# A change to a kernel

A Trainium2 kernel in raw Bass. Each change is traced through the code before it is run; then its result is given, and at the end why.

## The inputs

From the reference program:

~~~python
kernel_name = 'mk_seq_postln_d2_jaxref_r8_8f603c'
~~~

The reference program's inputs, by name, type and shape:

~~~text
L0_attn_hidden_states: float32 [16, 256, 128]
L0_attn_q_a: float32 [16, 128, 64]
L0_attn_q_b: float32 [16, 64, 8]
L0_attn_k_a: float32 [16, 128, 64]
L0_attn_k_b: float32 [16, 64, 8]
L0_attn_v_w: float32 [128, 128]
L0_attn_v_b: float32 [128]
L0_attn_o_w: float32 [128, 128]
L0_attn_o_b: float32 [128]
L0_ffn_w1_w: float32 [512, 128]
L0_ffn_w1_s: float32 [512]
L0_ffn_w2_w: float32 [512, 128]
L0_ffn_w2_s: float32 [512]
L0_ffn_h1_w: float32 [512, 512]
L0_ffn_h1_s: float32 [512]
L0_ffn_h2_w: float32 [512, 512]
L0_ffn_h2_s: float32 [512]
L0_ffn_w3_w: float32 [128, 512]
L0_ffn_w3_s: float32 [128]
L1_attn_W_qkv: float32 [128, 384]
L1_attn_b_qkv: float32 [384]
L1_attn_W_out: float32 [128, 128]
L1_attn_b_out: float32 [128]
L1_ffn_gate_W: float32 [8, 128]
L1_ffn_gate_b: float32 [8]
L1_ffn_wi_W: float32 [512, 128]
L1_ffn_wi_b: float32 [512]
L1_ffn_wo_W: float32 [128, 512]
L1_ffn_wo_b: float32 [128]
L1_ffn_lora_A: float32 [8, 4, 128]
L1_ffn_lora_B: float32 [8, 512, 4]
~~~

## The kernel

This version passes the check below. Parts that the changes do not touch are left out, as marked.

~~~python
from contextlib import ExitStack
import numpy as np
import concourse.bass as bass
from concourse import mybir
F32 = mybir.dt.float32
BF16 = mybir.dt.bfloat16
ALU = mybir.AluOpType
ACT = mybir.ActivationFunctionType
AX = mybir.AxisListType.X
P = 128
D = 128
HEADS = 16
HD = D // HEADS
SEQ = 256
BATCH = 16
SEQS = 2
TOK = SEQS * SEQ
TILES = TOK // P
CHUNKS = BATCH // SEQS
QB = SEQ // P
GROUP = 4
GROUPS = HEADS // GROUP
PARTS = 3
ROWS = PARTS * PARTS * HD
ROWSM = ROWS + PARTS
HID = 512
HB = HID // P
RANK = 64
EXPERTS = 8
LORA = 4
ER = EXPERTS * LORA
EPS = 1e-5
MASKED = -3.0e38
TWO_ONES = float(np.array([0x3F803F80], np.uint32).view(np.float32)[0])
DMA = 16
COLS = ["w1_s", "w2_s", "h1_s", "h2_s", "wi_b", "q_b", "k_b"]
COL_AT = {n: sum(1 if m in ("q_b", "k_b") else HB for m in COLS[:i]) for i, n in enumerate(COLS)}
NCOLS = COL_AT["k_b"] + 1
ROWS_OF = {"v_b0": D, "o_b0": D, "w3_s": D, "v_b1": D, "o_b1": D, "gate_b": EXPERTS, "wo_b": D}
# ... lines 40 to 77 stand in the diff
    def next_chunk(self, c):
        self.c = c
        self.of = {key: (s, per, dn - 1, k) for key, (s, per, dn, k) in self.of.items()}
    def used(self, key, sem, per, dn, k):
        self.of[key] = (sem, per, dn, k)
    def wait(self, engine, key):
        if key in self.of:
# ... lines 85 to 104 stand in the diff
        def sb(name, shape, dt=F32):
            return ctx.enter_context(nc.sbuf_tensor(name, shape, dt))
        def ps(name, shape):
# ... lines 108 to 110 left out
        ps_s1 = ps("ps_s1", [P, 2, 512])
        ps_s2 = ps("ps_s2", [P, 2, 512])
        ps_o = ps("ps_o", [P, 512])
        ps_m = ps("ps_m", [P, 512])
        ps_f = ps("ps_f", [P, 2, 512])
        wqb = sb("wqb", [RANK, HEADS, 2, HD])
        wq = {s: sb(f"wq{s}", [P, 2, D]) for s in (A0, A1)}
        wv = {s: sb(f"wv{s}", [P, D]) for s in (A0, A1)}
        wo = {s: sb(f"wo{s}", [P, D]) for s in (A0, A1)}
        w12 = sb("w12", [P, 2, HID])
        wh = sb("wh", [P, 2, HB, HID])
        w3 = sb("w3", [P, HB, D])
# ... lines 123 to 128 left out
        half_s = sb("half_s", [P, HB])
# ... lines 130 to 137 left out
        def col(name, i=0):
            return cols[:, COL_AT[name] + i:COL_AT[name] + i + 1]
        def row(name):
            return rows[:, ROW_AT[name]:ROW_AT[name] + ROWS_OF[name]]
        x = {s: sb(f"x{s}", [P, TILES, D]) for s in (A0, F0, A1, F1)}
        x["out"] = sb("xout", [P, TILES, D])
        xt = {s: sb(f"xt{s}", [P, TOK]) for s in (A0, F0, A1, F1)}
        resid = {s: sb(f"resid{s}", [P, TILES, D]) for s in (A0, A1, F1)}
        resid[F0] = x[F0]
        into = {A0: F0, F0: A1, A1: F1, F1: "out"}
        ln_sum = sb("ln_sum", [P, TILES, D])
# ... lines 149 to 152 left out
        split = sb("split", [P, 2, PARTS, TOK], BF16)
        rest = sb("rest", [P, 2, TOK])
        qrow = {s: sb(f"qrow{s}", [P, HEADS, TOK], BF16) for s in (A0, A1)}
        krow = {s: sb(f"krow{s}", [P, HEADS, TOK], BF16) for s in (A0, A1)}
        v = {s: sb(f"v{s}", [P, TILES, HEADS, 32]) for s in (A0, A1)}
        top = {s: sb(f"top{s}", [P, SEQS, QB, HEADS]) for s in (A0, A1)}
        tsplit = sb("tsplit", [HEADS, SEQS, PARTS, SEQ], BF16)
        trest = sb("trest", [HEADS, SEQ])
        prob = sb("prob", [P, 2, GROUP, QB * SEQ])
# ... lines 162 to 165 left out
        hid = sb("hid", [P, HB, TOK])
        gel = sb("gel", [P, HB, TOK])
# ... lines 168 to 181 left out
        loaded = sem("loaded")
# ... lines 183 to 186 left out
        part1 = per_stage("part1")
# ... lines 188 to 190 left out
        s1_full = per_stage("s1_full")
        maxed = per_stage("maxed")
# ... lines 193 to 195 left out
        s2_full = per_stage("s2_full")
        exped = per_stage("exped")
        causal = sem("causal")
        pv_full = per_stage("pv_full")
# ... lines 200 to 204 left out
        out_full = per_stage("out_full", range(4))
        ln = per_stage("ln", range(4))
        rstd = per_stage("rstd", range(4))
        biased = per_stage("biased", (A0, A1, F1))
        xt_full = per_stage("xt_full", range(3))
        xt_done = per_stage("xt_done", range(3))
        gate_full = sem("gate_full")
        tanhed = sem("tanhed")
        gated = sem("gated")
        hid_full = sem("hid_full")
        hid_done = sem("hid_done")
        gelued = sem("gelued")
        route_full = sem("route_full")
        routed = sem("routed")
        lora_full = sem("lora_full")
# ... lines 220 to 226 stand in the diff
        block = ctx.enter_context(nc.Block())
        @block.sync
        def _(sp):
            sp.dma_start(wqa, d_in["qk_a"]).then_inc(weights0, DMA)
            sp.dma_start(wqb[:], d_in["qk_b"]).then_inc(weights0, DMA)
            def load(s, dn, n):
                if not isinstance(n, int) or n:
                    sp.wait_ge(proj_full[A0], 3 * n)
# ... lines 235 to 242 stand in the diff
                            r = (i * PARTS + j) * HD
                            src = split[:, side, (i, j)[side], :]
                            sp.dma_start(dst[r:r + HD, :, :], src).then_inc(spread[s], DMA)
            def maxima(s, dn, n, b):
                sp.wait_ge(tparts[s], 8 * n + 4 * b + 4)
                for i in range(PARTS):
                    sp.dma_start(qrow[s][ROWS + i:ROWS + i + 1, :, b * SEQ:(b + 1) * SEQ],
                                 tsplit[:, b, i, :]).then_inc(trows[s], DMA)
# ... lines 251 to 257 stand in the diff
            nc.gpsimd.memset(ident[:], 0.0)
            nc.gpsimd.memset(above[:], 0.0)
            nc.gpsimd.memset(minus_half[:], -0.5)
            nc.gpsimd.iota(ranks[:], pattern=[[1, EXPERTS]], base=-EXPERTS, channel_multiplier=0,
                           allow_small_or_imprecise_dtypes=True)
            for s in (A0, A1):
                nc.gpsimd.memset(v[s][:].rearrange("p t h c -> p (t h c)"), 1.0 if s == A0 else float(np.sqrt(D)))
# ... lines 265 to 267 left out
                                    base=0, pattern=[[-1, P]], channel_multiplier=1)
            nc.gpsimd.affine_select(out=identb[:], in_=identb[:], compare_op=ALU.not_equal, fill=1.0,
                                    base=0, pattern=[[-1, P]], channel_multiplier=1)
# ... lines 271 to 297 stand in the diff
                    diag = prob[:, j % 2].rearrange("p h (k q) -> p h k q", k=2)[:, :, :, 0:P]
# ... lines 299 to 305 stand in the diff
                              (wh[:], "wh"), (w3raw, "w3"), (wq[A1][:], "qk_w1"), (wv[A1][:], "v_w1"),
                              (wo[A1][:], "o_w1"), (wi[:], "wi"), (wgl[:], "gl"), (wlb[:], "lb"), (wout[:], "wo")):
                act.dma_start(dst, d_in[name]).then_inc(weights, DMA)
# ... lines 309 to 328 stand in the diff
            def merge(s, dn, n):
                act.wait_ge(yt_full[s], 1 * n + 1)
                nc.scalar.activation(yt[:], ps_m[:], ACT.Copy).then_inc(yt_done[s], 1)
            def turn(s, dn, n):
# ... lines 333 to 341 stand in the diff
            def lora(s, dn, n):
                act.wait_ge(lora_full, 1 * n + 1)
                nc.scalar.activation(lowt[:], ps_f[0:ER, 1, :], ACT.Copy).then_inc(lora_done, 1)
# ... lines 345 to 351 stand in the diff
            for s in (A0, A1):
                nc.vector.memset(krow[s][64:96, :, :].rearrange("p h t -> p (h t)").bitcast(F32), TWO_ONES)
            dve.wait_ge(folded, 1)
            nc.vector.tensor_copy(wq[A0][:].rearrange("p a c -> p (a c)"), ps_m[:, 0:2 * D]).then_inc(wready, 1)
            dve.wait_ge(weights, NWEIGHTS)
            nc.vector.tensor_scalar(half_s[:], cols[:, COL_AT["w1_s"]:COL_AT["w1_s"] + HB], 0.5, None, ALU.mult).then_inc(wready, 1)
            dve.wait_ge(wready, 2)
            nc.vector.tensor_tensor(gate_s[:], half_s[:], cols[:, COL_AT["w2_s"]:COL_AT["w2_s"] + HB], ALU.mult).then_inc(wready, 1)
# ... lines 360 to 370 stand in the diff
                    nc.vector.tensor_copy(split[:, side, 1, :], r).then_inc(parts[s], 1)
# ... lines 372 to 397 stand in the diff
                dve.wait_ge(top_full[s], 2 * n + b + 1)
                nc.vector.tensor_copy(t[:, 0, :], src).then_inc(tparts[s], 1)
                dve.wait_ge(tparts[s], 8 * n + 4 * b + 1)
                nc.vector.tensor_tensor(trest[:], src, t[:, 0, :], ALU.subtract).then_inc(tparts[s], 1)
# ... lines 402 to 405 left out
            def outputs(s, dn, n, b, qb):
                i = QB * b + qb
                src = ps_m[:].rearrange("p (h c) -> p h c", c=32)
                dve.wait_ge(ot_full[s], 4 * n + i + 1)
                nc.vector.reciprocal(recip[:], src[:, :, HD]).then_inc(scaled[s], 1)
                dve.wait_ge(scaled[s], 8 * n + 2 * i + 1)
# ... lines 412 to 420 stand in the diff
                    dve.wait_ge(biased[s], 1 * n + 1)
                nc.vector.tensor_tensor(ln_sum[:], src.rearrange("p (t d) -> p t d", t=TILES), resid[s][:],
                                        ALU.add).then_inc(ln[s], 1)
                dve.wait_ge(ln[s], 5 * n + 1)
                for t in range(TILES):
                    done = nc.vector.bn_stats(ln_parts[:, t, :], ln_sum[:, t, :])
                done.then_inc(ln[s], 1)
                dve.wait_ge(ln[s], 5 * n + 2)
                nc.vector.memset(dve_carrier[:, s:s + 1], 0.0)
                for t in range(TILES):
                    done = nc.vector.bn_aggr(ln_stat[s][:, t, :], ln_parts[:, t, :])
# ... lines 432 to 437 stand in the diff
                for t in range(TILES):
# ... lines 439 to 453 stand in the diff
            def route(s, dn, n):
                src = ps_f[:, 0, 0:TILES * (EXPERTS + ER)].rearrange("p (t c) -> p t c", t=TILES)
                wide = [P, TILES, EXPERTS]
                def step(k, ins):
                    ins.then_inc(routed, 1)
                    dve.wait_ge(routed, 7 * n + k)
                dve.wait_ge(route_full, 1 * n + 1)
                step(1, nc.vector.tensor_tensor(logit[:], src[:, :, 0:EXPERTS], row("gate_b").unsqueeze(1).to_broadcast(wide), ALU.add))
                step(2, nc.vector.tensor_reduce(out=best[:], in_=logit[:], axis=AX, op=ALU.max))
                step(3, nc.vector.tensor_tensor(pick[:], logit[:], best[:].unsqueeze(2).to_broadcast(wide), ALU.is_ge))
                step(4, nc.vector.tensor_tensor(pick[:], pick[:], ranks[:].unsqueeze(1).to_broadcast(wide), ALU.mult))
                step(5, nc.vector.tensor_reduce(out=first[:], in_=pick[:], axis=AX, op=ALU.min))
                step(6, nc.vector.tensor_tensor(pick[:], pick[:], first[:].unsqueeze(2).to_broadcast(wide), ALU.is_equal))
                nc.vector.tensor_tensor(low[:].rearrange("p t (e r) -> p t e r", r=LORA),
# ... lines 468 to 475 stand in the diff
            for side in range(2):
                for h in range(HEADS):
                    at = ps_m[:, side * D:(side + 1) * D].rearrange("p (c h) -> p c h", h=HEADS)[:, :, h]
                    done = nc.tensor.matmul(at, wqa[:, h, side, :], wqb[:, h, side, :], start=True, stop=True)
# ... lines 480 to 531 stand in the diff
                for qb in range(QB):
# ... lines 533 to 552 stand in the diff
                else:
                    pe.wait_ge(exped[s], S2 * n + HEADS * b + GROUP * (j + 1))
                if b == 0 and j == 0:
                    pe.wait_ge(v_done[s], 1 * n + 1)
                last.wait(pe, "o")
                for kb in range(QB):
                    q0 = P * kb if s == A0 else 0
                    for g in range(GROUP):
                        done = nc.tensor.matmul(ps_o[32 * g:32 * g + 32, q0:SEQ], v[s][:, QB * b + kb, GROUP * j + g, :],
                                                prob[:, j % 2, g, kb * SEQ:(kb + 1) * SEQ - q0],
                                                start=kb == 0, stop=kb == QB - 1, skip_group_check=True)
                done.then_inc(pv_full[s], 1)
                last.used("o", o_done[s], SEQS * GROUPS, dn, GROUPS * b + j + 1)
            def outputs(s, dn, n, b, qb):
                if qb == 0:
                    pe.wait_ge(o_done[s], SEQS * GROUPS * n + GROUPS * (b + 1))
                last.wait(pe, "m")
                for j in range(GROUPS):
                    done = nc.tensor.transpose(ps_m[:, j * P:(j + 1) * P], osum[:, b, j, qb * P:(qb + 1) * P], ident[:])
                done.then_inc(ot_full[s], 1)
                last.used("m", scaled[s], 8, dn, 2 * (QB * b + qb) + 2)
            def merge(s, dn, n):
                pe.wait_ge(scaled[s], 8 * n + 8)
                last.wait(pe, "m")
                for t in range(TILES):
                    done = nc.tensor.transpose(ps_m[:, t * P:(t + 1) * P], y[:, t, :], ident[:])
                done.then_inc(yt_full[s], 1)
                last.used("m", yt_done[s], 1, dn, 1)
            def project(s, dn, n):
                pe.wait_ge(yt_done[s], 1 * n + 1)
                last.wait(pe, "m")
                for t in range(TILES):
                    done = nc.tensor.matmul(ps_m[:, t * D:(t + 1) * D], yt[:, t * P:(t + 1) * P], wo[s][:],
                                            start=True, stop=True)
                done.then_inc(out_full[s], 1)
                last.used("m", ln[s], 5, dn, 1)
            def turn(s, dn, n):
                key, bank = (("f", 1), ps_f[:, 1, :]) if s == F0 else ("m", ps_m[:])
                pe.wait_ge(ln[s], 5 * n + 5)
                last.wait(pe, key)
                for t in range(TILES):
# ... lines 594 to 620 stand in the diff
                wide = EXPERTS + ER
                for t in range(TILES):
                    done = nc.tensor.matmul(ps_f[:, 0, t * wide:(t + 1) * wide], xt[F1][:, t * P:(t + 1) * P], wgl[:],
                                            start=True, stop=True)
                done.then_inc(route_full, 1)
                last.used(("f", 0), routed, 7, dn, 7)
            def lora(s, dn, n):
                pe.wait_ge(routed, 7 * n + 7)
                last.wait(pe, ("f", 1))
                for t in range(TILES):
                    done = nc.tensor.transpose(ps_f[0:ER, 1, t * P:(t + 1) * P], low[:, t, :], ident[:])
                done.then_inc(lora_full, 1)
                last.used(("f", 1), lora_done, 1, dn, 1)
            def expert(s, dn, n, m):
                if m == 0:
                    pe.wait_ge(lora_done, 1 * n + 1)
                last.wait(pe, ("f", m % 2))
                nc.tensor.matmul(ps_f[:, m % 2, :], wi[:, m * P:(m + 1) * P], xt[F1][:], start=True, stop=False)
# ... lines 639 to 659 stand in the diff
    from concourse.bass_utils import run_bass_kernel_spmd
    a = {k: np.asarray(t) for k, t in inputs.items()}
    x = a["L0_attn_hidden_states"].reshape(BATCH * SEQ, D)
    def by_dim(w):
        return w.reshape(*w.shape[:-1], HEADS, HD).swapaxes(-1, -2).reshape(w.shape)
# ... lines 665 to 669 left out
    lay = {
        "x": x,
        "xt": x.T,
        "qk_a": np.stack([a["L0_attn_q_a"], a["L0_attn_k_a"]]).transpose(3, 1, 0, 2),
        "qk_b": np.stack([a["L0_attn_q_b"], a["L0_attn_k_b"]]).transpose(2, 1, 0, 3),
        "v_w0": a["L0_attn_v_w"].T,
        "o_w0": a["L0_attn_o_w"].T,
        "w12": np.stack([a["L0_ffn_w1_w"].T, a["L0_ffn_w2_w"].T], axis=1),
        "wh": np.stack([blocks(a["L0_ffn_h1_w"].T), blocks(a["L0_ffn_h2_w"].T)], axis=1),
# ... lines 679 to 701 left out
~~~

## The check

Each version is built for the chip and then run in the instruction-level simulator with its race detector on. The run must end, and the outputs must be finite and agree with the reference within bounds. A version can fail by a data race, a semaphore race, a deadlock, NaN or inf, wrong values, a read of memory that it has not written, or a refusal by the build. The simulator fills memory that was never written with NaN and refuses most reads of bytes that still belong to an earlier tile.

## Change 1, to the kernel above

~~~diff
--- before.py
+++ after.py
@@ -40,38 +40,52 @@
 ROW_AT = {n: sum(list(ROWS_OF.values())[:i]) for i, n in enumerate(ROWS_OF)}
 NROW = sum(ROWS_OF.values())
 A0, F0, A1, F1 = range(4)
-def part_x():
-    a, nxt, f = (A1, -1), (A0, 1), (F0, 0)
-    return [
-        ("pass1", *a, 0, 0), ("merge", A0, 0), ("pass1", *a, 0, 1), ("project", A0, 0), ("norm", A0, 0),
-        ("pass1", *a, 0, 2), ("turn", A0, 0), ("pass1", *a, 0, 3), ("maxima", *a, 0),
-        ("gated", *f, 0), ("pass1", *a, 1, 0), ("gated", *f, 1), ("pass1", *a, 1, 1), ("gated", *f, 2),
-        ("gated", *f, 3),
-        ("pass2", *a, 0, 0), ("hidden", *f, 0, 0), ("pass1", *a, 1, 2),
-        ("pass2", *a, 0, 1), ("values", *a, 0, 0), ("hidden", *f, 0, 1), ("pass1", *a, 1, 3),
-        ("pass2", *a, 0, 2), ("values", *a, 0, 1), ("maxima", *a, 1), ("hidden", *f, 0, 2),
-        ("qkv", *nxt), ("pass2", *a, 0, 3), ("values", *a, 0, 2), ("hidden", *f, 0, 3),
-        ("pass2", *a, 1, 0), ("values", *a, 0, 3), ("gelu", *f, 0), ("pass2", *a, 1, 1), ("values", *a, 1, 0),
-        ("outputs", *a, 0, 0), ("hidden", *f, 1, 0), ("outputs", *a, 0, 1), ("hidden", *f, 1, 1),
-        ("pass2", *a, 1, 2), ("values", *a, 1, 1), ("hidden", *f, 1, 2), ("pass2", *a, 1, 3),
-        ("values", *a, 1, 2), ("hidden", *f, 1, 3), ("values", *a, 1, 3), ("gelu", *f, 1),
-        ("outputs", *a, 1, 0), ("outputs", *a, 1, 1), ("down", *f), ("norm", *f),
-    ]
-def part_y():
-    a, nxt, f = (A0, 1), (A1, 0), (F1, -1)
-    return [
-        ("pass1", *a, 0, 0), ("merge", A1, -1), ("turn", F0, 0), ("pass1", *a, 0, 1), ("project", A1, -1),
-        ("norm", A1, -1), ("pass1", *a, 0, 2), ("turn", A1, -1), ("pass1", *a, 0, 3), ("maxima", *a, 0),
-        ("load", A0, 2), ("route", *f), ("pass1", *a, 1, 0), ("pass1", *a, 1, 1), ("lora", *f), ("expert", *f, 0),
-        ("pass2", *a, 0, 0), ("pass1", *a, 1, 2), ("expert", *f, 1),
-        ("pass2", *a, 0, 1), ("values", *a, 0, 0), ("expert", *f, 2), ("pass1", *a, 1, 3),
-        ("pass2", *a, 0, 2), ("values", *a, 0, 1), ("maxima", *a, 1), ("expert", *f, 3),
-        ("qkv", *nxt), ("pass2", *a, 0, 3), ("values", *a, 0, 2), ("down", *f), ("norm", *f),
-        ("pass2", *a, 1, 0), ("values", *a, 0, 3), ("pass2", *a, 1, 1), ("values", *a, 1, 0),
-        ("outputs", *a, 0, 0), ("pass2", *a, 1, 2), ("values", *a, 1, 1), ("outputs", *a, 0, 1),
-        ("pass2", *a, 1, 3), ("values", *a, 1, 2), ("store", *f), ("values", *a, 1, 3),
-        ("outputs", *a, 1, 0), ("outputs", *a, 1, 1),
-    ]
+BANKS1 = {A0: 3, A1: 4}
+def evenly(start, end, steps):
+    return [(start + (end - start) * (i + 0.5) / len(steps), step) for i, step in enumerate(steps)]
+def pass1(stage, dn, b):
+    return [("pass1", stage, dn, b, j, u) for j in range(GROUPS) for u in range(BANKS1[stage])]
+def pass2(stage, dn, b):
+    steps = []
+    for j in range(GROUPS):
+        for g in range(GROUP):
+            steps.append(("pass2", stage, dn, b, j, g))
+            if j and g == 1:
+                steps.append(("values", stage, dn, b, j - 1))
+    return steps
+def hidden(layer, dn):
+    return [("hidden", F0, dn, layer, m, k) for m in range(HB) for k in range(HB)]
+def order():
+    at = []
+    at += evenly(0.0, 1.0, pass2(A1, -1, 0)) + evenly(0.0, 0.72, pass1(A1, -1, 1)) + [(0.78, ("maxima", A1, -1, 1))]
+    at += [(0.0, ("load", A0, 1)), (0.06, ("values", A0, 0, 1, GROUPS - 1)), (0.09, ("outputs", A0, 0, 1, 0)),
+           (0.12, ("outputs", A0, 0, 1, 1)), (0.15, ("merge", A0, 0)), (0.19, ("project", A0, 0)), (0.22, ("sum", A0, 0)),
+           (0.28, ("norm", A0, 0)), (0.32, ("turn", A0, 0)),
+           (0.40, ("resid", A0, 1)), (0.40, ("qkv", A0, 1, 0)), (0.44, ("split", A0, 1, 0)), (0.50, ("qkv", A0, 1, 1)),
+           (0.54, ("split", A0, 1, 1)), (0.60, ("qkv", A0, 1, 2)), (0.62, ("split", A0, 1, 2))]
+    at += evenly(0.0, 0.12, [("expert", F1, -2, m) for m in range(HB)])
+    at += evenly(0.13, 0.28, [("down", F1, -2, t) for t in range(TILES)])
+    at += [(0.33, ("sum", F1, -2)), (0.36, ("norm", F1, -2)), (0.6, ("store", F1, -2))]
+    at += evenly(0.36, 0.68, [("gated", F0, 0, m, side) for m in range(HB) for side in range(2)])
+    at += evenly(0.70, 1.30, hidden(0, 0)) + [(1.33, ("gelu", F0, 0, 0))]
+    at += evenly(1.0, 2.0, pass2(A1, -1, 1)) + evenly(1.0, 1.72, pass1(A0, 1, 0)) + [(1.78, ("maxima", A0, 1, 0))]
+    at += [(1.06, ("values", A1, -1, 0, GROUPS - 1)), (1.12, ("outputs", A1, -1, 0, 0)), (1.2, ("outputs", A1, -1, 0, 1))]
+    at += evenly(1.48, 2.1, hidden(1, 0)) + [(2.14, ("gelu", F0, 0, 1))]
+    at += evenly(2.0, 3.0, pass2(A0, 1, 0)) + evenly(2.0, 2.66, pass1(A0, 1, 1)) + [(2.72, ("maxima", A0, 1, 1))]
+    at += [(2.06, ("values", A1, -1, 1, GROUPS - 1)), (2.10, ("outputs", A1, -1, 1, 0)), (2.14, ("outputs", A1, -1, 1, 1)),
+           (2.19, ("merge", A1, -1)), (2.24, ("project", A1, -1)), (2.28, ("sum", A1, -1)), (2.36, ("norm", A1, -1)),
+           (2.42, ("turn", A1, -1))]
+    at += evenly(2.28, 2.5, [("down", F0, 0, t) for t in range(TILES)])
+    at += [(2.52, ("sum", F0, 0)), (2.62, ("norm", F0, 0)), (2.66, ("turn", F0, 0)), (2.70, ("resid", A1, 0)),
+           (2.76, ("qkv", A1, 0, 0)), (2.80, ("split", A1, 0, 0)), (2.86, ("qkv", A1, 0, 1)),
+           (2.90, ("split", A1, 0, 1)), (2.96, ("qkv", A1, 0, 2)), (2.98, ("split", A1, 0, 2))]
+    at += evenly(3.0, 4.0, pass2(A0, 1, 1)) + evenly(3.3, 3.76, pass1(A1, 0, 0)) + [(3.82, ("maxima", A1, 0, 0))]
+    at += [(3.06, ("values", A0, 1, 0, GROUPS - 1)), (3.12, ("outputs", A0, 1, 0, 0)), (3.2, ("outputs", A0, 1, 0, 1)),
+           (3.1, ("resid", F1, -1)), (3.1, ("route", F1, -1)), (3.4, ("lora", F1, -1))]
+    return [step for _, step in sorted(at, key=lambda t: t[0])]
+ORDER = order()
+BEHIND = max(-step[2] for step in ORDER)
+AHEAD = max(step[2] for step in ORDER)
 class Last:
     def __init__(self):
         self.c, self.of = 0, {}
@@ -85,20 +99,22 @@
             sem, per, dn, k = self.of[key]
             engine.wait_ge(sem, per * (self.c + dn) + k)
 def walk(engine, steps, last=None):
-    def chunk(c, present):
+    def round_(c, present):
         if last:
             last.next_chunk(c)
-        for name, stage, dn, *args in part_x() + part_y():
+        for name, stage, dn, *args in ORDER:
             if name in steps and present(dn):
                 steps[name](stage, dn, c + dn, *args)
-    for c in range(-2, 2):
-        chunk(c, lambda dn: 0 <= c + dn < CHUNKS)
+    def some(c):
+        round_(c, lambda dn: 0 <= c + dn < CHUNKS)
+    for c in range(-AHEAD, BEHIND + 1):
+        some(c)
     before = dict(last.of) if last else None
-    with engine.Fori(2, CHUNKS - 2) as c:
-        chunk(c, lambda dn: True)
+    with engine.Fori(BEHIND + 1, CHUNKS - AHEAD) as c:
+        round_(c, lambda dn: True)
         assert not last or before == last.of, (before, last.of)
-    for c in range(CHUNKS - 2, CHUNKS + 1):
-        chunk(c, lambda dn: 0 <= c + dn < CHUNKS)
+    for c in range(CHUNKS - AHEAD, CHUNKS + BEHIND):
+        some(c)
 def build(nc, d_in, out):
     ctx = ExitStack()
     with ctx:
@@ -220,7 +236,7 @@
         lora_done = sem("lora_done")
         exp_full = sem("exp_full")
         relued = sem("relued")
-        S1 = {A0: SEQS * GROUPS * 3, A1: SEQS * GROUPS * 4}
+        S1 = {s: SEQS * GROUPS * BANKS1[s] for s in BANKS1}
         NSPREAD = 2 * PARTS * PARTS * DMA
         S2 = SEQS * HEADS
         NWEIGHTS = 14 * DMA
@@ -235,8 +251,9 @@
                     sp.wait_ge(biased[A0], 1 * n)
                 sp.dma_start(xt[A0][:], d_in["xt"][:, bass.ts(n, TOK)]).then_inc(loaded, DMA)
                 sp.dma_start(x[A0][:], d_in["x"][bass.ts(n, TOK), :].rearrange("(t p) d -> p t d", p=P)).then_inc(loaded, DMA)
-            def qkv(s, dn, n):
-                for side, dst in ((0, qrow[s]), (1, krow[s])):
+            def spread_rows(s, dn, n, side):
+                if side < 2:
+                    dst = (qrow, krow)[side][s]
                     sp.wait_ge(parts[s], 6 * n + 3 * side + 3)
                     for i in range(PARTS):
                         for j in range(PARTS):
@@ -251,7 +268,7 @@
             def store(s, dn, n):
                 sp.wait_ge(ln[F1], 5 * n + 5)
                 sp.dma_start(out[bass.ts(n, TOK), :].rearrange("(t p) d -> p t d", p=P), x["out"][:]).then_inc(stored, DMA)
-            walk(sp, dict(load=load, qkv=qkv, maxima=maxima, store=store))
+            walk(sp, dict(load=load, split=spread_rows, maxima=maxima, store=store))
             sp.wait_ge(stored, CHUNKS * DMA)
         @block.gpsimd
         def _(pool):
@@ -271,27 +288,23 @@
             nc.gpsimd.affine_select(out=above[:], in_=above[:], compare_op=ALU.is_ge, fill=MASKED,
                                     base=0, pattern=[[-1, P]], channel_multiplier=1).then_inc(made, 1)
             pool.wait_ge(weights, NWEIGHTS)
-            def residual(s, n, bias):
-                nc.gpsimd.tensor_tensor(resid[s][:], x[s][:], row(bias).unsqueeze(1).to_broadcast([P, TILES, D]),
-                                        ALU.add).then_inc(biased[s], 1)
-            def qkv(s, dn, n):
+            def add_bias(s, dn, n):
                 if s == A0:
                     pool.wait_ge(loaded, 2 * DMA * n + 2 * DMA)
+                elif s == A1:
+                    pool.wait_ge(ln[F0], 5 * n + 5)
                 else:
-                    pool.wait_ge(ln[F0], 5 * n + 5)
+                    pool.wait_ge(ln[A1], 5 * n + 5)
                 if not isinstance(n, int) or n:
                     pool.wait_ge(ln[s], 5 * n - 4)
-                residual(s, n, "o_b0" if s == A0 else "o_b1")
-            def route(s, dn, n):
-                pool.wait_ge(ln[A1], 5 * n + 5)
-                if not isinstance(n, int) or n:
-                    pool.wait_ge(ln[F1], 5 * n - 4)
-                residual(F1, n, "wo_b")
-            def norm(s, dn, n):
+                bias = row({A0: "o_b0", A1: "o_b1", F1: "wo_b"}[s])
+                nc.gpsimd.tensor_tensor(resid[s][:], x[s][:], bias.unsqueeze(1).to_broadcast([P, TILES, D]),
+                                        ALU.add).then_inc(biased[s], 1)
+            def deviation(s, dn, n):
                 pool.wait_ge(ln[s], 5 * n + 4)
                 nc.gpsimd.tensor_tensor(ln_rstd[s][:], ln_var[s][:], minus_half[:], ALU.pow).then_inc(rstd[s], 1)
-            def pass2(s, dn, n, b, j):
-                if s == A0:
+            def mask(s, dn, n, b, j, g):
+                if s == A0 and g == GROUP - 1:
                     pool.wait_ge(exped[A0], S2 * n + HEADS * b + GROUP * (j + 1))
                     k = GROUPS * b + j
                     nc.gpsimd.tensor_tensor(pool_carrier[:, k:k + 1], minus_half[:, 0:1], minus_half[:, 0:1], ALU.add)
@@ -299,7 +312,7 @@
                     nc.gpsimd.affine_select(out=diag, in_=diag, compare_op=ALU.is_ge, fill=0.0, base=0,
                                             pattern=[[0, GROUP], [0, QB], [1, P]],
                                             channel_multiplier=-1).then_inc(causal, 1)
-            walk(pool, dict(qkv=qkv, route=route, norm=norm, pass2=pass2))
+            walk(pool, dict(resid=add_bias, sum=deviation, pass2=mask))
         @block.scalar
         def _(act):
             for dst, name in ((wv[A0][:], "v_w0"), (wo[A0][:], "o_w0"), (cols[:], "cols"), (w12[:], "w12"),
@@ -309,20 +322,19 @@
             act.dma_start(rows[:], d_in["rows"].partition_broadcast(P)).then_inc(weights, DMA)
             act.wait_ge(wready, 5)
             last = Last()
-            def qkv(s, dn, n):
-                for side, bias in ((0, "q_b"), (1, "k_b")):
+            def qkv(s, dn, n, side):
+                if side < 2:
                     act.wait_ge(proj_full[s], 3 * n + side + 1)
                     nc.scalar.activation(split[:, side, 0, :], ps_m[:], ACT.Identity,
-                                         bias=0.0 if s == A0 else col(bias)).then_inc(part1[s], 1)
-            def pass2(s, dn, n, b, j):
+                                         bias=0.0 if s == A0 else col(("q_b", "k_b")[side])).then_inc(part1[s], 1)
+            def pass2(s, dn, n, b, j, g):
                 wide = SEQ + P if s == A0 else QB * SEQ
-                last.wait(act, ("prob", j % 2))
-                for g in range(GROUP):
-                    k = HEADS * b + GROUP * j + g
-                    act.wait_ge(s2_full[s], S2 * n + k + 1)
-                    nc.scalar.activation(prob[:, j % 2, g, 0:wide], ps_s2[:, g % 2, 0:wide], ACT.Exp,
-                                         scale=1.0 / float(np.sqrt(np.float32(HD))) if s == A0 else 1.0).then_inc(exped[s], 1)
-                last.used(("prob", j % 2), pv_full[s], SEQS * GROUPS, dn, GROUPS * b + j + 1)
+                if g == 0:
+                    last.wait(act, ("prob", j % 2))
+                    last.used(("prob", j % 2), pv_full[s], SEQS * GROUPS, dn, GROUPS * b + j + 1)
+                act.wait_ge(s2_full[s], S2 * n + HEADS * b + GROUP * j + g + 1)
+                nc.scalar.activation(prob[:, j % 2, g, 0:wide], ps_s2[:, g % 2, 0:wide], ACT.Exp,
+                                     scale=1.0 / float(np.sqrt(np.float32(HD))) if s == A0 else 1.0).then_inc(exped[s], 1)
             def values(s, dn, n, b, j):
                 act.wait_ge(pv_full[s], SEQS * GROUPS * n + GROUPS * b + j + 1)
                 nc.scalar.activation(osum[:, b, j, :], ps_o[:, 0:SEQ], ACT.Copy).then_inc(o_done[s], 1)
@@ -333,9 +345,10 @@
                 act.wait_ge(xt_full[s], 1 * n + 1)
                 src = ps_f[:, 1, :] if s == F0 else ps_m[:]
                 nc.scalar.activation(xt[into[s]][:], src, ACT.Copy).then_inc(xt_done[s], 1)
-            def gated_(s, dn, n, m):
-                act.wait_ge(gate_full, 2 * HB * n + 2 * m + 1)
-                nc.scalar.activation(hid[:, m, :], ps_f[:, 0, :], ACT.Tanh, scale=half_s[:, m:m + 1]).then_inc(tanhed, 1)
+            def tanh(s, dn, n, m, side):
+                if side == 0:
+                    act.wait_ge(gate_full, 2 * HB * n + 2 * m + 1)
+                    nc.scalar.activation(hid[:, m, :], ps_f[:, 0, :], ACT.Tanh, scale=half_s[:, m:m + 1]).then_inc(tanhed, 1)
             def gelu(s, dn, n, layer):
                 act.wait_ge(hid_done, 2 * HB * n + HB * (layer + 1))
                 nc.scalar.activation(hidden_of[layer][:], hidden_of[layer][:], ACT.Gelu).then_inc(gelued, 1)
@@ -345,7 +358,7 @@
             def expert(s, dn, n, m):
                 act.wait_ge(exp_full, HB * n + m + 1)
                 nc.scalar.activation(hid[:, m, :], ps_f[:, m % 2, :], ACT.Relu, bias=col("wi_b", m)).then_inc(relued, 1)
-            walk(act, dict(qkv=qkv, pass2=pass2, values=values, merge=merge, turn=turn, gated=gated_, gelu=gelu,
+            walk(act, dict(qkv=qkv, pass2=pass2, values=values, merge=merge, turn=turn, gated=tanh, gelu=gelu,
                            lora=lora, expert=expert), last)
         @block.vector
         def _(dve):
@@ -360,11 +373,12 @@
             nc.vector.tensor_tensor(w3[:], w3raw, row("w3_s").unsqueeze(1).to_broadcast([P, HB, D]), ALU.mult).then_inc(wready, 1)
             dve.wait_ge(made, 2)
             nc.vector.memset(recip[:], 0.0).then_inc(wready, 1)
-            def qkv(s, dn, n):
-                for side, bias in ((0, "q_b"), (1, "k_b")):
+            last = Last()
+            def split_(s, dn, n, side):
+                if side < 2:
                     r = rest[:, side, :]
                     dve.wait_ge(part1[s], 2 * n + side + 1)
-                    nc.vector.scalar_tensor_tensor(out=r, in0=ps_m[:], scalar=0.0 if s == A0 else col(bias),
+                    nc.vector.scalar_tensor_tensor(out=r, in0=ps_m[:], scalar=0.0 if s == A0 else col(("q_b", "k_b")[side]),
                                                    in1=split[:, side, 0, :], op0=ALU.add,
                                                    op1=ALU.subtract).then_inc(parts[s], 1)
                     dve.wait_ge(parts[s], 6 * n + 3 * side + 1)
@@ -372,26 +386,25 @@
                     dve.wait_ge(parts[s], 6 * n + 3 * side + 2)
                     nc.vector.tensor_tensor(split[:, side, 2, :], r, split[:, side, 1, :],
                                             ALU.subtract).then_inc(parts[s], 1)
+                    return
                 dve.wait_ge(proj_full[s], 3 * n + 3)
                 bias = row("v_b0" if s == A0 else "v_b1").rearrange("p (h c) -> p h c", c=HD)
                 for t in range(TILES):
                     done = nc.vector.tensor_tensor(v[s][:, t, :, 0:HD], ps_m[:, t * D:(t + 1) * D].rearrange("p (h c) -> p h c", c=HD),
                                                    bias, ALU.add)
                 done.then_inc(v_done[s], 1)
-            def pass1(s, dn, n, b, j):
-                units = S1[s] // (SEQS * GROUPS)
-                for u in range(units):
-                    k = (GROUPS * b + j) * units + u
-                    dve.wait_ge(s1_full[s], S1[s] * n + k + 1)
-                    bank = ps_s1[:, k % 2, :]
-                    h = GROUP * j
-                    if s == A0 and u == 0:
-                        dst, src = top[s][:, b, 0, h:h + 4], bank.rearrange("p (h k) -> p h k", h=4)
-                    else:
-                        qb, pair = (1, u - 1) if s == A0 else (u % 2, u // 2)
-                        dst = top[s][:, b, qb, h + 2 * pair:h + 2 * pair + 2]
-                        src = bank.rearrange("p (h k) -> p h k", h=2)
-                    nc.vector.tensor_reduce(out=dst, in_=src, axis=AX, op=ALU.max, negate=True).then_inc(maxed[s], 1)
+            def pass1(s, dn, n, b, j, u):
+                k = (GROUPS * b + j) * BANKS1[s] + u
+                dve.wait_ge(s1_full[s], S1[s] * n + k + 1)
+                bank = ps_s1[:, k % 2, :]
+                h = GROUP * j
+                if s == A0 and u == 0:
+                    dst, src = top[s][:, b, 0, h:h + 4], bank.rearrange("p (h k) -> p h k", h=4)
+                else:
+                    qb, pair = (1, u - 1) if s == A0 else (u % 2, u // 2)
+                    dst = top[s][:, b, qb, h + 2 * pair:h + 2 * pair + 2]
+                    src = bank.rearrange("p (h k) -> p h k", h=2)
+                nc.vector.tensor_reduce(out=dst, in_=src, axis=AX, op=ALU.max, negate=True).then_inc(maxed[s], 1)
             def maxima(s, dn, n, b):
                 src = ps_m[0:HEADS, 0:SEQ]
                 t = tsplit[:, b]
@@ -412,9 +425,11 @@
                 nc.vector.tensor_tensor(y[:, i, :].rearrange("p (h c) -> p h c", c=HD), src[:, :, 0:HD],
                                         recip[:].unsqueeze(2).to_broadcast([P, HEADS, HD]),
                                         ALU.mult).then_inc(scaled[s], 1)
-            def norm(s, dn, n):
+            def sum_(s, dn, n):
                 src = ps_m[:] if s in (A0, A1) else ps_f[:, 0, :]
                 dve.wait_ge(out_full[s], 1 * n + 1)
+                last.wait(dve, "ln_sum")
+                last.used("ln_sum", ln[s], 5, dn, 5)
                 if s == F0:
                     dve.wait_ge(ln[A0], 5 * n + 5)
                 else:
@@ -432,6 +447,7 @@
                 done.then_inc(ln[s], 1)
                 dve.wait_ge(ln[s], 5 * n + 3)
                 nc.vector.tensor_scalar(ln_var[s][:], ln_stat[s][:, :, 1], EPS, None, ALU.add).then_inc(ln[s], 1)
+            def norm(s, dn, n):
                 dve.wait_ge(rstd[s], 1 * n + 1)
                 if s == F1 and (not isinstance(n, int) or n):
                     dve.wait_ge(stored, DMA * n)
@@ -439,15 +455,19 @@
                     done = nc.vector.tensor_scalar(x[into[s]][:, t, :], ln_sum[:, t, :], ln_stat[s][:, t, 0:1],
                                                    ln_rstd[s][:, t:t + 1], ALU.subtract, ALU.mult)
                 done.then_inc(ln[s], 1)
-            def gated_(s, dn, n, m):
-                dve.wait_ge(tanhed, HB * n + m + 1)
-                nc.vector.scalar_tensor_tensor(out=hid[:, m, :], in0=hid[:, m, :], scalar=1.0, in1=ps_f[:, 0, :],
-                                               op0=ALU.add, op1=ALU.mult).then_inc(gated, 1)
+            def gate(s, dn, n, m, side):
+                if side == 0:
+                    dve.wait_ge(tanhed, HB * n + m + 1)
+                    nc.vector.scalar_tensor_tensor(out=hid[:, m, :], in0=hid[:, m, :], scalar=1.0, in1=ps_f[:, 0, :],
+                                                   op0=ALU.add, op1=ALU.mult).then_inc(gated, 1)
+                    return
                 dve.wait_ge(gate_full, 2 * HB * n + 2 * m + 2)
                 dve.wait_ge(gated, 2 * HB * n + 2 * m + 1)
                 nc.vector.scalar_tensor_tensor(out=hid[:, m, :], in0=ps_f[:, 1, :], scalar=gate_s[:, m:m + 1],
                                                in1=hid[:, m, :], op0=ALU.mult, op1=ALU.mult).then_inc(gated, 1)
-            def hidden(s, dn, n, layer, m):
+            def hidden(s, dn, n, layer, m, k):
+                if k < HB - 1:
+                    return
                 dve.wait_ge(hid_full, 2 * HB * n + HB * layer + m + 1)
                 nc.vector.tensor_scalar(hidden_of[layer][:, m, :], ps_f[:, m % 2, :], col(("h1_s", "h2_s")[layer], m), None,
                                         ALU.mult).then_inc(hid_done, 1)
@@ -468,8 +488,8 @@
                                         src[:, :, EXPERTS:].rearrange("p t (e r) -> p t e r", r=LORA),
                                         pick[:].unsqueeze(3).to_broadcast([P, TILES, EXPERTS, LORA]),
                                         ALU.mult).then_inc(routed, 1)
-            walk(dve, dict(qkv=qkv, pass1=pass1, maxima=maxima, outputs=outputs, norm=norm, gated=gated_,
-                           hidden=hidden, route=route))
+            walk(dve, dict(split=split_, pass1=pass1, maxima=maxima, outputs=outputs, sum=sum_, norm=norm, gated=gate,
+                           hidden=hidden, route=route), last)
         @block.tensor
         def _(pe):
             pe.wait_ge(weights0, 2 * DMA)
@@ -480,52 +500,51 @@
             done.then_inc(folded, 1)
             pe.wait_ge(wready, 5)
             last = Last()
-            def qkv(s, dn, n):
-                if s == A0:
-                    pe.wait_ge(loaded, 2 * DMA * n + 2 * DMA)
-                else:
-                    pe.wait_ge(xt_done[F0], 1 * n + 1)
-                for side in range(2):
-                    last.wait(pe, "m")
+            def qkv(s, dn, n, side):
+                if side == 0:
+                    if s == A0:
+                        pe.wait_ge(loaded, 2 * DMA * n + 2 * DMA)
+                    else:
+                        pe.wait_ge(xt_done[F0], 1 * n + 1)
+                last.wait(pe, "m")
+                if side < 2:
                     nc.tensor.matmul(ps_m[:], wq[s][:, side, :], xt[s][:], start=True, stop=True).then_inc(proj_full[s], 1)
                     last.used("m", parts[s], 6, dn, 3 * side + 1)
-                last.wait(pe, "m")
+                    return
                 for t in range(TILES):
                     done = nc.tensor.matmul(ps_m[:, t * D:(t + 1) * D], xt[s][:, t * P:(t + 1) * P], wv[s][:],
                                             start=True, stop=True)
                 done.then_inc(proj_full[s], 1)
                 last.used("m", v_done[s], 1, dn, 1)
-            def pass1(s, dn, n, b, j):
-                if b == 0 and j == 0:
+            def pass1(s, dn, n, b, j, u):
+                if b == 0 and j == 0 and u == 0:
                     pe.wait_ge(spread[s], NSPREAD * n + NSPREAD)
-                units = S1[s] // (SEQS * GROUPS)
                 def keys(h, blocks):
                     return krow[s][0:ROWS, h, b * SEQ:b * SEQ + blocks * P]
                 def queries(h, qb):
                     return qrow[s][0:ROWS, h, b * SEQ + qb * P:b * SEQ + (qb + 1) * P]
                 def mask(at):
                     return nc.tensor.matmul(at, identb[:], above[:], start=False, stop=True, skip_group_check=True)
-                for u in range(units):
-                    k = (GROUPS * b + j) * units + u
-                    bank = ps_s1[:, k % 2, :]
-                    last.wait(pe, ("s1", k % 2))
-                    if s == A0 and u == 0:
-                        for g in range(GROUP):
-                            at = bank[:, g * P:(g + 1) * P]
-                            nc.tensor.matmul(at, queries(GROUP * j + g, 0), keys(GROUP * j + g, 1), start=True, stop=False,
-                                             skip_group_check=True)
-                            done = mask(at)
-                    else:
-                        qb, pair = (1, u - 1) if s == A0 else (u % 2, u // 2)
-                        for g in range(2):
-                            h = GROUP * j + 2 * pair + g
-                            at = bank[:, g * SEQ:(g + 1) * SEQ]
-                            done = nc.tensor.matmul(at, queries(h, qb), keys(h, 2), start=True, stop=s == A1,
-                                                    skip_group_check=True)
-                            if s == A0:
-                                done = mask(at[:, P:])
-                    done.then_inc(s1_full[s], 1)
-                    last.used(("s1", k % 2), maxed[s], S1[s], dn, k + 1)
+                k = (GROUPS * b + j) * BANKS1[s] + u
+                bank = ps_s1[:, k % 2, :]
+                last.wait(pe, ("s1", k % 2))
+                if s == A0 and u == 0:
+                    for g in range(GROUP):
+                        at = bank[:, g * P:(g + 1) * P]
+                        nc.tensor.matmul(at, queries(GROUP * j + g, 0), keys(GROUP * j + g, 1), start=True, stop=False,
+                                         skip_group_check=True)
+                        done = mask(at)
+                else:
+                    qb, pair = (1, u - 1) if s == A0 else (u % 2, u // 2)
+                    for g in range(2):
+                        h = GROUP * j + 2 * pair + g
+                        at = bank[:, g * SEQ:(g + 1) * SEQ]
+                        done = nc.tensor.matmul(at, queries(h, qb), keys(h, 2), start=True, stop=s == A1,
+                                                skip_group_check=True)
+                        if s == A0:
+                            done = mask(at[:, P:])
+                done.then_inc(s1_full[s], 1)
+                last.used(("s1", k % 2), maxed[s], S1[s], dn, k + 1)
             def maxima(s, dn, n, b):
                 pe.wait_ge(maxed[s], S1[s] * n + S1[s] // SEQS * (b + 1))
                 last.wait(pe, "m")
@@ -533,20 +552,19 @@
                     done = nc.tensor.transpose(ps_m[0:HEADS, qb * P:(qb + 1) * P], top[s][:, b, qb, :], ident[:])
                 done.then_inc(top_full[s], 1)
                 last.used("m", tparts[s], 8, dn, 4 * b + 2)
-            def pass2(s, dn, n, b, j):
-                if j == 0:
+            def pass2(s, dn, n, b, j, g):
+                if j == 0 and g == 0:
                     pe.wait_ge(trows[s], 2 * PARTS * DMA * n + PARTS * DMA * (b + 1))
-                for g in range(GROUP):
-                    h = GROUP * j + g
-                    bank = ps_s2[:, g % 2, :]
-                    last.wait(pe, ("s2", g % 2))
-                    for kb in range(QB):
-                        q0 = P * kb if s == A0 else 0
-                        done = nc.tensor.matmul(bank[:, kb * SEQ:(kb + 1) * SEQ - q0],
-                                                krow[s][0:ROWSM, h, b * SEQ + kb * P:b * SEQ + (kb + 1) * P],
-                                                qrow[s][0:ROWSM, h, b * SEQ + q0:(b + 1) * SEQ], start=True, stop=True)
-                    done.then_inc(s2_full[s], 1)
-                    last.used(("s2", g % 2), exped[s], S2, dn, HEADS * b + h + 1)
+                h = GROUP * j + g
+                bank = ps_s2[:, g % 2, :]
+                last.wait(pe, ("s2", g % 2))
+                for kb in range(QB):
+                    q0 = P * kb if s == A0 else 0
+                    done = nc.tensor.matmul(bank[:, kb * SEQ:(kb + 1) * SEQ - q0],
+                                            krow[s][0:ROWSM, h, b * SEQ + kb * P:b * SEQ + (kb + 1) * P],
+                                            qrow[s][0:ROWSM, h, b * SEQ + q0:(b + 1) * SEQ], start=True, stop=True)
+                done.then_inc(s2_full[s], 1)
+                last.used(("s2", g % 2), exped[s], S2, dn, HEADS * b + h + 1)
             def values(s, dn, n, b, j):
                 if s == A0:
                     pe.wait_ge(causal, SEQS * GROUPS * n + GROUPS * b + j + 1)
@@ -594,27 +612,25 @@
                     done = nc.tensor.transpose(bank[:, t * P:(t + 1) * P], x[into[s]][:, t, :], ident[:])
                 done.then_inc(xt_full[s], 1)
                 last.used(key, xt_done[s], 1, dn, 1)
-            def gated_(s, dn, n, m):
-                if m == 0:
+            def gate(s, dn, n, m, side):
+                if m == 0 and side == 0:
                     pe.wait_ge(xt_done[A0], 1 * n + 1)
-                for side in range(2):
-                    last.wait(pe, ("f", side))
-                    nc.tensor.matmul(ps_f[:, side, :], w12[:, side, m * P:(m + 1) * P], xt[F0][:], start=True,
-                                     stop=True).then_inc(gate_full, 1)
-                    last.used(("f", side), gated, 2 * HB, dn, 2 * m + 1 + side)
-            def hidden(s, dn, n, layer, m):
-                if m == 0:
-                    if layer == 0:
+                last.wait(pe, ("f", side))
+                nc.tensor.matmul(ps_f[:, side, :], w12[:, side, m * P:(m + 1) * P], xt[F0][:], start=True,
+                                 stop=True).then_inc(gate_full, 1)
+                last.used(("f", side), gated, 2 * HB, dn, 2 * m + 1 + side)
+            def hidden(s, dn, n, layer, m, k):
+                if k == 0:
+                    if m == 0 and layer == 0:
                         pe.wait_ge(gated, 2 * HB * n + 2 * HB)
-                    else:
+                    elif m == 0:
                         pe.wait_ge(gelued, 2 * n + 1)
-                last.wait(pe, ("f", m % 2))
-                src = (hid, gel)[layer]
-                for k in range(HB):
-                    done = nc.tensor.matmul(ps_f[:, m % 2, :], wh[:, layer, k, m * P:(m + 1) * P], src[:, k, :],
-                                            start=k == 0, stop=k == HB - 1)
-                done.then_inc(hid_full, 1)
-                last.used(("f", m % 2), hid_done, 2 * HB, dn, HB * layer + m + 1)
+                    last.wait(pe, ("f", m % 2))
+                done = nc.tensor.matmul(ps_f[:, m % 2, :], wh[:, layer, k, m * P:(m + 1) * P], (hid, gel)[layer][:, k, :],
+                                        start=k == 0, stop=k == HB - 1)
+                if k == HB - 1:
+                    done.then_inc(hid_full, 1)
+                    last.used(("f", m % 2), hid_done, 2 * HB, dn, HB * layer + m + 1)
             def route(s, dn, n):
                 pe.wait_ge(xt_done[A1], 1 * n + 1)
                 last.wait(pe, ("f", 0))
@@ -639,21 +655,22 @@
                 nc.tensor.matmul(ps_f[:, m % 2, :], wlb[:, m * P:(m + 1) * P], lowt[:], start=False,
                                  stop=True).then_inc(exp_full, 1)
                 last.used(("f", m % 2), relued, HB, dn, m + 1)
-            def down(s, dn, n):
-                if s == F0:
-                    pe.wait_ge(gelued, 2 * n + 2)
-                else:
-                    pe.wait_ge(relued, HB * n + HB)
-                last.wait(pe, ("f", 0))
+            def down(s, dn, n, t):
+                if t == 0:
+                    if s == F0:
+                        pe.wait_ge(gelued, 2 * n + 2)
+                    else:
+                        pe.wait_ge(relued, HB * n + HB)
+                    last.wait(pe, ("f", 0))
                 w = w3 if s == F0 else wout
-                for t in range(TILES):
-                    for k in range(HB):
-                        done = nc.tensor.matmul(ps_f[:, 0, t * D:(t + 1) * D], hid[:, k, t * P:(t + 1) * P], w[:, k, :],
-                                                start=k == 0, stop=k == HB - 1)
-                done.then_inc(out_full[s], 1)
-                last.used(("f", 0), ln[s], 5, dn, 1)
+                for k in range(HB):
+                    done = nc.tensor.matmul(ps_f[:, 0, t * D:(t + 1) * D], hid[:, k, t * P:(t + 1) * P], w[:, k, :],
+                                            start=k == 0, stop=k == HB - 1)
+                if t == TILES - 1:
+                    done.then_inc(out_full[s], 1)
+                    last.used(("f", 0), ln[s], 5, dn, 1)
             walk(pe, dict(qkv=qkv, pass1=pass1, maxima=maxima, pass2=pass2, values=values, outputs=outputs,
-                          merge=merge, project=project, turn=turn, gated=gated_, hidden=hidden, route=route,
+                          merge=merge, project=project, turn=turn, gated=gate, hidden=hidden, route=route,
                           lora=lora, expert=expert, down=down), last)
 def kernel(**inputs):
     import concourse.bacc as bacc
~~~

### Trace

1. Hunks in order.
 - `part_x`/`part_y` are replaced by one list `ORDER`, sorted by a time. `BANKS1`, `BEHIND` and `AHEAD` are new.
 - `walk` runs one list per round. The prologue, `Fori` and epilogue bounds come from `BEHIND`/`AHEAD`.
 - `S1` is built from `BANKS1`.
 - SP: `qkv` becomes `split` per side (split, qrow, krow, `spread`).
 - Pool: one `add_bias` (resid, x, `biased`), `deviation` at step `sum`, and the mask only at g==3.
 - ACT: `qkv` per side, `pass2` per g (prob, ps_s2), tanh at side 0.
 - DVE: `split_`, `pass1` per u, `norm` cut into `sum_` and `norm` with key `ln_sum`, `gate` per side, `hidden` at k==3.
 - PE: qkv, pass1, pass2, gate, hidden and down are cut into units (ps_m, ps_s1, ps_s2, ps_f).

2. Rounds. The dn values run from -2 to 1, so BEHIND=2 and AHEAD=1. The prologue is c=-1,0,1,2, `Fori(3, 7)` gives 3..6, and the epilogue is 7,8,9. Chunk 0 of A0 starts at c=-1; F1 dn=-2 of chunk 7 falls in c=9. In the loop, c-2≥1 and c+1≤7. Does `assert before == last.of` hold? Round 2 has all four dn values present, so every key ends as in a loop round.

3. Names and arguments. `("hidden", F0, dn, layer, m, k)` meets `hidden(s, dn, n, layer, m, k)`. `("qkv", A0, 1, 0)` meets `qkv(s, dn, n, side)` on ACT and PE; the `split` steps reach DVE and SP. `sum` reaches Pool and DVE, `norm` only DVE, `resid` only Pool. Each step has its handlers.

4. Deadlock: does any wait need a later step? All engines walk one order.
 - A0: qkv0 .40, split0 .44, qkv1 .50, split1 .54, qkv2 .60, split2 .62. PE qkv1 waits `parts` 6n+1, given by split0; qkv2 waits 6n+4, given by split1. A1 at 2.76, 2.80, 2.86, 2.90, 2.96, 2.98 is the same.
 - `norm` waits `rstd`, made by Pool at `sum`, which waits ln 5n+4; DVE now issues that inside `sum_`.
 - `sum` F1 (dn -2) needs `biased[F1]` from resid F1 (dn -1) at 3.1 of the round before. `sum` A1 (-1) needs resid A1 (0) of the round before.
 - Load A0 (dn 1) at 0.0 comes before resid/qkv at .40. It waits proj_full 3n and biased n, from the round before.
No forward wait appears.

5. The prob ring. A pass2 phase has 19 entries, 1/19 apart: j0 g0..3, j1 g0, g1, values 0, j1 g2 and so on. values 3 stands at .06 of the next phase, between .026 and .079. ACT j=2 g=0 waits `pv_full` of j=0, which PE issues after j1 g1. Next phase j=0 waits j=2 (already issued); j=1 starts at about .237 and waits j=3, issued at .06. `last.used` is now recorded at g==0, before values is issued; the waiter stands two groups later, so the value k=4b+j+1 is unchanged. Across A0 b1 → A1 b0 the key shifts dn 1→0, giving 8c+8, exactly the count after values (A0,0,1,3). The suspicion closes.

6. Causal. Pool masks at g==3, waiting for exped 4(j+1). PE values j of A0 waits causal 8n+4b+j+1; values j comes after j+1 g1, so the mask is earlier in the list. One increment per (b, j) remains.

7. split buffer. ACT rewrites `split[:, side, 0, :]` for A1 at 2.76. Can the spread DMAs of A0 (.44, .54) still be reading? PE pass1 A0 b=0 first unit, just after 1.0, waits 288n+288; the A1 matmul is later on PE and ACT waits `proj_full`. For A1→A0, pass1 A1 b=0 at 3.3 waits spread[A1] before .40 of the next round. DVE writes come behind `part1`. Closed.

8. qrow/krow rewrite. A0 spreads for c+1 at .44; the last readers are pass2 A0 b1 in 3..4 of the round before. SP waits parts ← part1 ← proj_full ← PE, whose matmuls complete in program order per the Trainium skill's TensorE page. A1: readers end at 2.0, the write is at 2.80.

9. tsplit by b. b1: .78 (A1), 2.72 (A0); b0: 1.78 (A0), 3.82 (A1). Each DMA group is awaited at the first pass2 of 1.0, 3.0, 2.0 and the next 0.0, always before the next PE transpose for the same b. For the same reason the `trows` b1 DMAs cannot fill the b0 count early. Likewise `loaded` and `stored`: a new load stands behind `proj_full`/`biased`, and a new store behind DVE's `stored` wait.

10. osum and y. A0 b1 outputs at .09, .12; A1 values write osum b0 from about .34, after outputs A0 b0 at 3.2. A1 b1 writes from 1.34, after .12. A0 b0 writes from 2.34, after 1.2. A0 b1 writes from 3.34, after 2.14. y: A0 tiles 0,1 are written at 3.12, after merge A1 at 2.19; A1 tiles 0,1 at 1.12, after merge A0 at .15. `ot_full` orders DVE behind the PE reads.

11. v. v[A0] is rewritten at .62, the last reader is at .06; v[A1] at 2.98, last reader 2.06. `proj_full` 3n+3 covers both.

12. hid and ps_f. expert F1 writes hid at 0–.12 and down reads it at .13–.28. The gate matmul at .38 waits ("f",0), ln[F1] first increment, which follows out_full; tanh waits gate_full. Is hid still read by down F0 when relu writes? down F0 ends at 2.5, route at 3.1 waits ln[F0] 5n+1, expert is later. Layer 0 runs .70–1.30, gelu 1.33, layer 1 1.48–2.1, gelu 2.14, down 2.28. The definition of `hidden_of` is left out, but the diff does not alter it. No other ps_f user falls within an accumulation group: turn F0 (bank 1) at 2.66, route 3.1, lora 3.4. A `start=True` in the same bank and quadrants between the matmuls of another group would clear its bits (the Trainium skill's PSUM page); here every group in a `ps_f` bank is closed before the next starts.

13. ps_m. Key "m" is used from .09 to .78 in the order outputs, merge, project (released by ln+1, after `sum`), turn, qkv ×3, maxima; from 1.12 to 1.78 outputs, maxima; from 2.10 to 2.96 outputs, merge, project, turn, maxima, qkv ×3; from 3.12 to 3.82 outputs, maxima. `sum` A0 at .22 comes before turn .32, `sum` A1 at 2.28 before turn 2.42. Closed.

14. ln_sum. The pairs are .22/.28 A0, .33/.36 F1, 2.28/2.36 A1, 2.52/2.62 F0; none interleaves. The `ln_sum` key waits ln 5 of the previous pair. x[F1] is rewritten at 2.36: its Pool reader, resid F1 of c-2, was awaited by `sum` F1 at .33 (biased c-1). x[A1] is rewritten at 2.62: resid A1 of c-1 was awaited by `sum` A1 at 2.28. resid rewrites wait ln 5n-4, the preceding sum. resid[F0] is x[F0], rewritten at .28 after sum F0 of the round before.

15. xt. xt[F1] is written at 2.42 after the experts at .12; ACT waits xt_full behind them on PE. xt[A1] at 2.66 follows the A1 qkv of the round before. xt[F0] at .32 follows the last gate. `low`/`lowt`: route and lora at 3.1/3.4 stand after the previous experts.

16. Operands and shapes are those of the passing code; no tensor grows. pass1 index k=(4b+j)*BANKS1+u keeps bank k%2 and value k+1.

17. Weighing: no fault found. The riskiest access is the ACT rewrite of `split` beside spread DMAs, closed by `pe.wait_ge(spread[s], NSPREAD * n + NSPREAD)` ahead of the next qkv. The forecast is a pass, with a residual risk in the length of the order and the left-out lines.

Verdict before the run: it passes the check (chance of passing: 85 in 100).

### Result

The version passed the check.

## Why change 1 passed

A near version failed with a data race:

~~~text
RaceCondition: Single-core race (core 0)
WRITE(ln_sum) without proper synchronization with prior op READ(ln_sum) which is DVE instruction #377, but this WRITE is only synchronized with DVE instructions through #375.
Prior Instruction I-2703 : DVE TensorScalarPtr wait:S[rstd0]>=3 out=[dt.float32@x1_set:[[512, 128], [1, 128]]] in=[dt.float32@ln_sum_set:[[512, 128], [1, 128]], dt.float32@ln_stat0_set:[[8, 128], [1, 1]], dt.float32@ln_rstd0_set:[[4, 128], [1, 1]]] op0=AluOpType.subtract reverse0=False op1=AluOpType.mult reverse1=False apply_transpose=False is_tensor_scalar_addr=False is_scalar_tensor_tensor=False is_tensor_tensor_scan=False negate_second_output=False 
[cut]
~~~

From that version to this one:

~~~diff
--- before.py
+++ after.py
@@ -374,4 +374,5 @@
             dve.wait_ge(made, 2)
             nc.vector.memset(recip[:], 0.0).then_inc(wready, 1)
+            last = Last()
             def split_(s, dn, n, side):
                 if side < 2:
@@ -428,4 +429,6 @@
                 src = ps_m[:] if s in (A0, A1) else ps_f[:, 0, :]
                 dve.wait_ge(out_full[s], 1 * n + 1)
+                last.wait(dve, "ln_sum")
+                last.used("ln_sum", ln[s], 5, dn, 5)
                 if s == F0:
                     dve.wait_ge(ln[A0], 5 * n + 5)
@@ -487,5 +490,5 @@
                                         ALU.mult).then_inc(routed, 1)
             walk(dve, dict(split=split_, pass1=pass1, maxima=maxima, outputs=outputs, sum=sum_, norm=norm, gated=gate,
-                           hidden=hidden, route=route))
+                           hidden=hidden, route=route), last)
         @block.tensor
         def _(pe):
~~~

`sum_` and `norm` share one `ln_sum` across four stages. The new order puts `("sum", F1, -2)` at 0.33, right after `("norm", A0, 0)` at 0.28. `sum_` for F1 waits only `out_full[F1]` and `biased[F1]`, and neither proves that the A0 `norm` has finished reading.

In the near version the prior read is a TensorScalarPtr that waits `rstd0` >= 3 and writes `x1`. That is `norm` of A0 with n=2, so round c=2, the first in which F1 at dn=-2 exists (n=0). The unordered write is likely F1's `ln_sum` add; the message does not print it. It was synchronised only through #375, while the read is #377.

`last.wait(dve, "ln_sum")` now makes each sum wait for count 5n+5 of the previous stage's `ln`, which the last `tensor_scalar` of `norm` raises. The `last.used` recorded in `sum_` already names 5. The matching `norm` precedes the next sum in every pair (0.22/0.28, 0.33/0.36, 2.28/2.36, 2.52/2.62), so the wait can be met. Passing `last` to `walk` shifts dn each round.

The old order had `norm` of F0 next after A0, protected by `dve.wait_ge(ln[A0], 5 * n + 5)`. The deciding rule is the checker's, from the message: DVE program order alone does not order this read before this write.

The trace in hindsight. The forecast was right. Step 14 decided it: it lists the four pairs, finds "none interleaves", and closes reuse with "The `ln_sum` key waits ln 5 of the previous pair". The near run shows that this key is needed. Step 17 names `split` as the riskiest access; its closing wait holds, but the run points to `ln_sum`. Recounted: rounds -1 to 2, 3 to 6, 7 to 9; 19 entries per pass2 phase; `NSPREAD` 288; `biased` c-1 at the F1 sum. Step 12 leans on the left-out definition of `hidden_of` and says so. The pass settles, for the simulator, the doubts about the length of the order; it settles nothing about the chip.

To carry over. When a reorder cuts a stage in two around a shared scratch buffer, list each consecutive user in the new order and find the wait that covers the previous user's last read, even on the same DVE queue. Check too that a count recorded before its increment is issued still comes before the next waiter.
